# A change to a kernel

A Trainium2 kernel in raw Bass. Each change is traced through the code before it is run; then its result is given, and at the end why.

## The inputs

From the reference program:

~~~python
kernel_name = 'mk_adj_resnorm_d1_adj_r2_ba96ea'
_drawn_inputs = setup_inputs
def setup_inputs(seed: int=0):
    np.random.seed(seed)
    _w = jnp.asarray
    def _rec_inputs():
        import jax
        import jax.numpy as jnp
        _gk = jax.random.key(seed)
        x = 7.22e-05 + 1 * jax.random.normal(jax.random.fold_in(_gk, 1), (128, 64, 512), jnp.float32)
        _a = jax.random.bernoulli(jax.random.fold_in(_gk, 2), 0.0625, (64, 64))
        _a = jnp.logical_or(_a, jnp.eye(64, dtype=bool))
        _af = _a.astype(jnp.float32)
        adj = _af
        return (x, adj)
    x, adj = _rec_inputs()
    def _L0_gnn_setup():
        import jax, jax.numpy as jnp
        import numpy as np
        EPS = 1e-08
        def _row_stochastic_causal(A, causal_mask):
            A = A * causal_mask
            deg = jnp.maximum(A.sum(axis=-1, keepdims=True), EPS)
            return A / deg
        key = jax.random.key(seed)
        k = jax.random.split(key, 5)
        B, N, D = (4, 1024, 512)
        s = 1.0 / np.sqrt(D)
        h = jax.random.normal(k[0], (B, N, D), dtype=jnp.float32)
        W_lang = jax.random.normal(k[1], (D, D), dtype=jnp.float32) * s
        W_grav = jax.random.normal(k[2], (D, D), dtype=jnp.float32) * s
        W_V = jax.random.normal(k[3], (D, D), dtype=jnp.float32) * s
        W_O = jax.random.normal(k[4], (D, D), dtype=jnp.float32) * s
        causal_mask = jnp.tril(jnp.ones((N, N), dtype=jnp.float32))
        gate_logit = jnp.zeros((), jnp.float32)
        log_sigma = jnp.zeros((), jnp.float32)
        return {'h': h, 'causal_mask': causal_mask, 'W_lang': W_lang, 'W_grav': W_grav, 'W_V': W_V, 'W_O': W_O, 'gate_logit': gate_logit, 'log_sigma': log_sigma}
    _L0_gnn_all = _L0_gnn_setup()
    _L0_gnn_in = {k: v for k, v in _L0_gnn_all.items() if k in ('W_lang', 'W_grav', 'W_V', 'W_O', 'gate_logit', 'log_sigma')}
    del _L0_gnn_all
    return {'x': x, 'adj': adj, 'L0_gnn_W_lang': _L0_gnn_in['W_lang'], 'L0_gnn_W_grav': _L0_gnn_in['W_grav'], 'L0_gnn_W_V': _L0_gnn_in['W_V'], 'L0_gnn_W_O': _L0_gnn_in['W_O'], 'L0_gnn_gate_logit': _L0_gnn_in['gate_logit'], 'L0_gnn_log_sigma': _L0_gnn_in['log_sigma']}
def setup_inputs(seed=0):
    import zlib
    import numpy as np
    out = dict(_drawn_inputs(seed))
    spreads = {}
    factors = {}
    for name, (base, spread) in spreads.items():
        noise = np.random.default_rng([zlib.crc32(name.encode()), seed]).standard_normal(out[name].shape)
        drawn = base * np.exp(spread * noise) if base else spread * noise
        out[name] = jnp.asarray(drawn.astype(out[name].dtype))
    for name, factor in factors.items():
        out[name] = (out[name] * factor).astype(out[name].dtype)
    return out
~~~

## The kernel

This version passes the check below. Lines that stand in the diff are not repeated here, as marked.

~~~python
from contextlib import ExitStack
import concourse.bass as bass
from concourse import mybir
from concourse.alu_op_type import AluOpType as ALU
ACT = mybir.ActivationFunctionType
F32 = mybir.dt.float32
F32R = mybir.dt.float32r
AX_X = mybir.AxisListType.X
P = 128
EPS_DEG = 1e-8
EPS_LN = 1e-5
LANG, GRAV = 0, 1
def adj_resnorm(nc, x, adj, w_lang, w_grav, w_v, w_o, gate_logit, log_sigma, out):
    NGRAPH, N, D = x.shape
    DC = D // P
    TILES = 4
    ROWS = TILES * P
    GROUPS = NGRAPH * N // ROWS
    RING = 4
    ZJOBS, VJOBS, TJOBS, OJOBS = 2 * DC, TILES, DC, TILES
    JOBS = ZJOBS + VJOBS + TJOBS + OJOBS
    HI_JOBS = ZJOBS + VJOBS + TJOBS
    SETUP_JOBS = DC + 2 * DC + DC
    assert ROWS == 512 and P == 2 * N and D == 512 and JOBS % RING == 0 and SETUP_JOBS % RING == 0
    assert GROUPS % 2 == 0 and GROUPS >= 4
    x_rows = x.rearrange("(g t a) n d -> g t (a n) d", t=TILES, a=2)
    out_rows = out.rearrange("(g t a) n d -> g t (a n) d", t=TILES, a=2)
    AHEAD = SETUP_JOBS
    def first_job(g):
# ... lines 30 to 37 stand in the diff
        def sem(name):
            return ctx.enter_context(nc.semaphore(name))
        ring = [ctx.enter_context(nc.psum_tensor(f"ring{i}", [P, 512], F32)) for i in range(RING)]
        gram = ctx.enter_context(nc.psum_tensor("gram", [P, TILES, 2, P], F32))
        small = ctx.enter_context(nc.psum_tensor("small", [P, TILES, 2, P], F32))
        ident = sb("ident", [P, P])
        mask = sb("mask", [P, P])
        scal = sb("scal", [P, 9])
# ... lines 46 to 52 stand in the diff
        u_hi = sb("u_hi", [P, 2, DC, D], F32R)
        u_lo = sb("u_lo", [P, 2, DC, D], F32R)
        c_hi = sb("c_hi", [P, DC, D], F32R)
        c_lo = sb("c_lo", [P, DC, D], F32R)
        xs = [sb(f"x{i}", [P, TILES, D]) for i in range(2)]
        hT_hi = [sb(f"hT_hi{i}", [P, DC, ROWS], F32R) for i in range(2)]
        hT_lo = [sb(f"hT_lo{i}", [P, DC, ROWS], F32R) for i in range(2)]
        yT_hi = sb("yT_hi", [P, DC, 2, ROWS], F32R)
# ... lines 61 to 66 stand in the diff
        norm2 = sb("norm2", [P, TILES, 2])
        cols = sb("cols", [P, TILES, 2])
        clamped = sb("clamped", [P, TILES])
        exp_bias = sb("exp_bias", [P, TILES])
        att = sb("att", [P, TILES, 2, P])
        rowsum = sb("rowsum", [P, TILES, 2])
        norm = sb("norm", [P, TILES])
        least_sum = sb("least_sum", [P, TILES, 2])
        deg = sb("deg", [P, TILES, 2])
        deg_r = sb("deg_r", [P, TILES, 2])
        factor = sb("factor", [P, TILES, 2])
        kmat = sb("kmat", [P, TILES, P])
# ... lines 79 to 90 stand in the diff
        consts = sem("consts")
        scalars = sem("scalars")
        sigma_exp = sem("sigma_exp")
        ring_filled = sem("ring_filled")
        hi_written = sem("hi_written")
        ring_drained = sem("ring_drained")
        gram_filled = sem("gram_filled")
        raw_copied = sem("raw_copied")
        rawT_filled = sem("rawT_filled")
        sym_ready = sem("sym_ready")
        diag_ready = sem("diag_ready")
        clamp_ready = sem("clamp_ready")
        cols_ready = sem("cols_ready")
        norm_ready = sem("norm_ready")
        spread_filled = sem("spread_filled")
        lang0_ready = sem("lang0_ready")
        lang_ready = sem("lang_ready")
        dist_ready = sem("dist_ready")
        exp_ready = sem("exp_ready")
        grav_ready = sem("grav_ready")
        sums_ready = sem("sums_ready")
        factor_ready = sem("factor_ready")
        grav_scaled = sem("grav_scaled")
        k_ready = sem("k_ready")
        kT_filled = sem("kT_filled")
        kT_hi_ready = sem("kT_hi_ready")
        kT_lo_ready = sem("kT_lo_ready")
        stats_ready = sem("stats_ready")
        moments_ready = sem("moments_ready")
        var_ready = sem("var_ready")
        rstd_ready = sem("rstd_ready")
        out_ready = sem("out_ready")
        def over_tiles(a):
            return a[:, :].rearrange("p (t m) -> p t m", t=1).to_broadcast([P, TILES, P])
        def groups(eng, first, middle, last):
            first(0, 0)
            with eng.Fori(0, GROUPS // 2 - 1) as pair:
                middle(pair * 2 + 1, 1)
                middle(pair * 2 + 2, 0)
            last(GROUPS - 1, 1)
# ... lines 131 to 142 stand in the diff
                for t in range(TILES):
                    sp.wait_ge(ring_drained, first_job(g) + (ZJOBS + t + 1))
                    src = x_rows[bass.ds(g + 1, 1), t].rearrange("g p d -> (g p) d")
                    sp.dma_start(xs[1 - par][:, t, :], src).then_inc(x_loaded[1 - par], 16)
            def store(g):
                for t in range(TILES):
                    sp.wait_ge(out_ready, g * TILES + (t + 1))
                    dst = out_rows[bass.ds(g, 1), t].rearrange("g p d -> (g p) d")
                    sp.dma_start(dst, res[:, t, :]).then_inc(out_stored, 16)
            def turn(g, par):
                load(g, par)
                store(g - 1)
            groups(sp, lambda g, par: None, turn, lambda g, par: store(g - 1))
            store(GROUPS - 1)
            sp.wait_ge(out_stored, 16 * TILES * GROUPS)
        @block.gpsimd
        def _(pool):
# ... lines 160 to 170 stand in the diff
                pool.dma_start(mask[a * N:(a + 1) * N, a * N:(a + 1) * N], adj).then_inc(small_loaded, 16)
            pool.dma_start(scal[:, 0:1], gate_logit.partition_broadcast(P)).then_inc(small_loaded, 16)
            pool.dma_start(scal[:, 1:2], log_sigma.partition_broadcast(P)).then_inc(small_loaded, 16)
            pool.wait_ge(small_loaded, 64)
            pool.affine_select(out=mask[:, :], in_=mask[:, :], compare_op=ALU.not_equal, fill=0.0,
                               base=0, pattern=[[-1, P]], channel_multiplier=1).then_inc(consts, 1)
            pool.wait_ge(scalars, 8)
            def norms(g):
                pool.wait_ge(diag_ready, g * 8 + 8)
                pool.tensor_tensor(exp_bias[:, :], norm2[:, :, GRAV], exponent_scale[:, :],
                                   ALU.mult).then_inc(cols_ready, 1)
                pool.tensor_copy(cols[:, :, GRAV], norm2[:, :, GRAV]).then_inc(cols_ready, 1)
                pool.tensor_scalar(clamped[:, :], norm2[:, :, LANG], EPS_DEG * EPS_DEG, None,
                                   ALU.max).then_inc(clamp_ready, 1)
                pool.wait_ge(clamp_ready, g + 1)
                pool.tensor_tensor(cols[:, :, LANG], clamped[:, :], minus_half[:, :],
                                   ALU.pow).then_inc(cols_ready, 1)
                pool.tensor_tensor(norm[:, :], clamped[:, :], plus_half[:, :], ALU.pow).then_inc(norm_ready, 1)
# ... lines 189 to 212 stand in the diff
            def take(job):
                if not (isinstance(job, int) and job < RING):
                    pe.wait_ge(ring_drained, job - (RING - 1))
            def split3(psum, pairs):
                n = 0
                for a_hi, a_lo, b_hi, b_lo in pairs:
                    for a, b in ((a_hi, b_hi), (a_hi, b_lo), (a_lo, b_hi)):
                        n += 1
# ... lines 221 to 250 stand in the diff
                    take(job + (off + c))
                    for t in range(TILES):
                        last = pe.transpose(ring[(off + c) % RING][:, t * P:(t + 1) * P],
                                            xs[par][:, t, c * P:(c + 1) * P], ident[:, :])
                    last.then_inc(ring_filled, 1)
            def z_job(job, k, par):
                which, j = divmod(k, DC)
                take(job + k)
                pairs = []
                for i in range(j + 1):
                    pairs.append((u_hi[:, which, i, j * P:(j + 1) * P], u_lo[:, which, i, j * P:(j + 1) * P],
                                  hT_hi[par][:, i, :], hT_lo[par][:, i, :]))
                split3(ring[k % RING][:, :], pairs).then_inc(ring_filled, 1)
            def v_job(job, off, t, par):
                take(job + off)
                tile = slice(t * P, (t + 1) * P)
                split3(ring[off % RING][:, :],
# ... lines 268 to 279 stand in the diff
                pe.wait_ge(raw_copied, g * 2 + 2)
                for t in range(TILES):
                    for w in range(2):
                        last = pe.transpose(small[:, t, w, :], raw[:, t, w, :], ident[:, :])
                last.then_inc(rawT_filled, 1)
            def spread(g):
                pe.wait_ge(cols_ready, g * 3 + 3)
                pe.wait_ge(sym_ready, g + 1)
                for t in range(TILES):
                    for w in range(2):
                        last = pe.transpose(small[:, t, w, :], cols[:, t, w:w + 1].to_broadcast([P, P]), ident[:, :])
                last.then_inc(spread_filled, 1)
            def k_transposes(g):
                pe.wait_ge(k_ready, g * TILES + TILES)
                for t in range(TILES):
                    last = pe.transpose(small[:, t // 2, t % 2, :], kmat[:, t, :], ident[:, :])
                last.then_inc(kT_filled, 1)
            def out_jobs(job, off, g):
                pe.wait_ge(kT_lo_ready, g + 1)
                for t in range(TILES):
                    take(job + (off + t))
                    split3(ring[(off + t) % RING][:, :],
# ... lines 302 to 330 stand in the diff
            set_up_c(2 * DC + TJOBS)
            groups(pe, lambda g, par: turn(g, par, post=False), turn, lambda g, par: turn(g, par, ahead=False))
            k_transposes(GROUPS - 1)
            out_jobs(GROUPS * JOBS + (AHEAD - TJOBS), 0, GROUPS - 1)
        @block.scalar
        def _(act):
            act.wait_ge(small_loaded, 64)
            act.activation(scal[:, 2:3], scal[:, 0:1], ACT.Exp, scale=-1.0).then_inc(sigma_exp, 1)
            act.activation(scal[:, 3:4], scal[:, 1:2], ACT.Exp).then_inc(sigma_exp, 1)
            def hi(job, dst, src, scale=1.0):
                act.wait_ge(ring_filled, job + 1)
                act.activation(dst, src, ACT.Copy, scale=scale).then_inc(hi_written, 1)
            def z_hi(job, k):
                which, j = divmod(k, DC)
                hi(job + k, yT_hi[:, j, which, :], ring[k % RING][:, :])
            def exps(g):
                act.wait_ge(dist_ready, g + 1)
                for t in range(TILES):
                    act.activation(expd[:, t, :], dist[:, t, :], ACT.Exp, bias=exp_bias[:, t:t + 1],
# ... lines 350 to 356 stand in the diff
            def kT_hi_part(g):
# ... lines 358 to 363 stand in the diff
                z_hi(job, 1)
                if post:
                    exps(g - 1)
                z_hi(job, 2)
# ... lines 368 to 392 stand in the diff
                    job = which * DC + i
                    act.wait_ge(ring_filled, job + 1)
                    a = act.activation(u_hi[:, which, i, i * P:(i + 1) * P], bank[:, i * P:(i + 1) * P],
                                       ACT.Copy, scale=0.5)
                    if i < DC - 1:
                        a = act.activation(u_hi[:, which, i, (i + 1) * P:], bank[:, (i + 1) * P:], ACT.Copy)
# ... lines 399 to 410 stand in the diff
        def _(dve):
            def lo(count, dst, src, hi_part):
                dve.wait_ge(hi_written, count)
                dve.tensor_tensor(dst, src, hi_part.bitcast(F32), ALU.subtract).then_inc(ring_drained, 1)
            def z_lo(base, k):
                which, j = divmod(k, DC)
                lo(base + (k + 1), yT_lo[:, j, which, :], ring[k % RING][:, :], yT_hi[:, j, which, :])
            def symmetric(g):
                dve.wait_ge(diag_ready, g * 8 + 8)
                dve.wait_ge(rawT_filled, g + 1)
                dve.tensor_tensor(sym[:, :, :, :], small[:, :, :, :], raw[:, :, :, :],
                                  ALU.add).then_inc(sym_ready, 1)
                dve.wait_ge(sym_ready, g + 1)
                dve.scalar_tensor_tensor(out=lang0[:, :, :], in0=sym[:, :, LANG, :], scalar=0.0,
                                         in1=over_tiles(mask), op0=ALU.max, op1=ALU.mult).then_inc(lang0_ready, 1)
            def diagonals(g):
                dve.wait_ge(raw_copied, g * 2 + 2)
                for t in range(TILES):
                    for w in range(2):
                        dve.tensor_tensor_reduce(sym[:, t, w, :], raw[:, t, w, :], ident[:, :], 2.0, 0.0, ALU.mult,
                                                 ALU.add, norm2[:, t, w:w + 1]).then_inc(diag_ready, 1)
            def distances(g):
                dve.wait_ge(spread_filled, g + 1)
                dve.scalar_tensor_tensor(out=dist[:, :, :], in0=sym[:, :, GRAV, :], scalar=-2.0,
                                         in1=small[:, :, GRAV, :], op0=ALU.mult, op1=ALU.add).then_inc(dist_ready, 1)
                dve.wait_ge(lang0_ready, g + 1)
                dve.tensor_tensor(att[:, :, LANG, :], lang0[:, :, :], small[:, :, LANG, :],
                                  ALU.mult).then_inc(lang_ready, 1)
            def gravity(g):
                dve.wait_ge(exp_ready, g * TILES + TILES)
                dve.scalar_tensor_tensor(out=att[:, :, GRAV, :], in0=expd[:, :, :], scalar=1.0,
                                         in1=over_tiles(mask), op0=ALU.min, op1=ALU.mult).then_inc(grav_ready, 1)
                dve.wait_ge(grav_ready, g + 1)
                dve.wait_ge(lang_ready, g + 1)
                dve.tensor_reduce(rowsum[:, :, :], att[:, :, :, :], AX_X, ALU.add).then_inc(sums_ready, 1)
# ... lines 446 to 451 stand in the diff
                for t in range(TILES):
                    dve.scalar_tensor_tensor(out=kmat[:, t, :], in0=att[:, t, LANG, :],
                                             scalar=factor[:, t, LANG:LANG + 1], in1=grav_s[:, t, :],
                                             op0=ALU.mult, op1=ALU.add).then_inc(k_ready, 1)
            def kT_lo_part(g):
                dve.wait_ge(kT_hi_ready, g + 1)
                dve.tensor_tensor(kT_lo[:, :, :], small[:, 0:2, :, :].rearrange("p t w m -> p (t w) m"),
                                  kT_hi[:, :, :].bitcast(F32), ALU.subtract).then_inc(kT_lo_ready, 1)
            def residual(job, off, g, par):
                if not isinstance(g, int) or g > 0:
                    dve.wait_ge(out_stored, g * (16 * TILES))
                for t in range(TILES):
                    dve.wait_ge(ring_filled, job + (off + t + 1))
                    dve.tensor_tensor(res[:, t, :], ring[(off + t) % RING][:, :], xs[par][:, t, :],
                                      ALU.add).then_inc(ring_drained, 1)
                for t in range(TILES):
                    dve.wait_ge(ring_drained, job + (off + t + 1))
                    dve.bn_stats(stats[:, t, :], res[:, t, :]).then_inc(stats_ready, 1)
            def aggregate():
                for t in range(TILES):
                    dve.bn_aggr(moments[:, t, :], stats[:, t, :]).then_inc(moments_ready, 1)
            def normalise(g):
                dve.wait_ge(rstd_ready, g + 1)
# ... lines 475 to 480 stand in the diff
                z_lo(base, 0)
                if post:
                    distances(g - 1)
                z_lo(base, 1)
                z_lo(base, 2)
                if post:
                    gravity(g - 1)
# ... lines 488 to 523 stand in the diff
            dve.wait_ge(scalars, 2)
            dve.reciprocal(scal[:, 5:6], scal[:, 4:5]).then_inc(scalars, 1)
            dve.reciprocal(scal[:, 8:9], scal[:, 6:7]).then_inc(scalars, 1)
            dve.wait_ge(scalars, 4)
            dve.tensor_scalar(scal[:, 7:8], scal[:, 8:9], -0.5, None, ALU.mult).then_inc(scalars, 1)
            dve.tensor_copy(w_pair[:, :, 0], scal[:, 5:6].to_broadcast([P, TILES])).then_inc(scalars, 1)
            dve.wait_ge(scalars, 6)
# ... lines 531 to 537 stand in the diff
                    dve.wait_ge(hi_written, which * DC + i + 1)
                    d = dve.scalar_tensor_tensor(
                        out=u_lo[:, which, i, i * P:(i + 1) * P], in0=bank[:, i * P:(i + 1) * P], scalar=0.5,
                        in1=u_hi[:, which, i, i * P:(i + 1) * P].bitcast(F32), op0=ALU.mult, op1=ALU.subtract)
                    if i < DC - 1:
                        d = dve.tensor_tensor(u_lo[:, which, i, (i + 1) * P:], bank[:, (i + 1) * P:],
                                              u_hi[:, which, i, (i + 1) * P:].bitcast(F32), ALU.subtract)
# ... lines 545 to 558 stand in the diff
            dve.wait_ge(stats_ready, GROUPS * TILES)
            aggregate()
            normalise(GROUPS - 1)
_INS = ['x', 'adj', 'L0_gnn_W_lang', 'L0_gnn_W_grav', 'L0_gnn_W_V', 'L0_gnn_W_O',
        'L0_gnn_gate_logit', 'L0_gnn_log_sigma']
def kernel(**inputs):
    import numpy as _np
    import concourse.bacc as _bacc
    from concourse import mybir as _mybir
    from concourse.bass_utils import run_bass_kernel_spmd as _run
    nc = _bacc.Bacc("TRN2", target_bir_lowering=False, num_devices=1)
    arrays, args = {}, []
    for name in _INS:
        a = _np.ascontiguousarray(inputs[name])
        if a.ndim == 0:
            a = a.reshape(1)
        arrays[f"in_{name}_dram"] = a
        args.append(nc.dram_tensor(f"in_{name}_dram", a.shape, _mybir.dt.from_np(a.dtype), kind="ExternalInput").ap())
    shape = inputs["x"].shape
    args.append(nc.dram_tensor("out_0_dram", shape, _mybir.dt.float32, kind="ExternalOutput").ap())
    adj_resnorm(nc, *args)
    r = _run(nc, [arrays], core_ids=[0])
    return r.results[0]["out_0_dram"]
~~~

## The check

Each version is built for the chip and then run in the instruction-level simulator with its race detector on. The run must end, and the outputs must be finite and agree with the reference within bounds. A version can fail by a data race, a semaphore race, a deadlock, NaN or inf, wrong values, a read of memory that it has not written, or a refusal by the build. The simulator fills memory that was never written with NaN and refuses most reads of bytes that still belong to an earlier tile.

## Change 1, to the kernel above

~~~diff
--- before.py
+++ after.py
@@ -30,8 +30,6 @@
         return AHEAD + OJOBS if isinstance(g, int) and g == 0 else g * JOBS + AHEAD
     def first_hi(g):
         return g * HI_JOBS + (SETUP_JOBS + TJOBS)
-    def xT_done_job(g):
-        return AHEAD + TJOBS if isinstance(g, int) and g == 0 else g * JOBS + (AHEAD - 1)
     with ExitStack() as ctx:
         def sb(name, shape, dt=F32):
             return ctx.enter_context(nc.sbuf_tensor(name, shape, dt))
@@ -46,7 +44,6 @@
         exponent_scale = sb("exponent_scale", [P, TILES])
         w_pair = sb("w_pair", [P, TILES, 2])
         minus_half = sb("minus_half", [P, TILES])
-        minus_one = sb("minus_one", [P, TILES, 2])
         plus_half = sb("plus_half", [P, TILES])
         ln_eps = sb("ln_eps", [P, TILES])
         w_rows = [sb(f"w_rows{i}", [P, DC, D]) for i in range(4)]
@@ -61,6 +58,9 @@
         yT_lo = sb("yT_lo", [P, DC, 2, ROWS], F32R)
         v_hi = sb("v_hi", [P, TILES, D], F32R)
         v_lo = sb("v_lo", [P, TILES, D], F32R)
+        w_hi = [yT_hi[:, :, i, :] for i in range(2)] + [v_hi[:, :, :]]
+        w_lo = [yT_lo[:, :, i, :] for i in range(2)] + [v_lo[:, :, :]]
+        woT_hi, woT_lo = hT_hi[1], hT_lo[1]
         raw, sym = (w_rows[0][:, 2 * i:2 * i + 2, :].rearrange("p c (a w m) -> p (c a) w m", w=2, m=P)
                     for i in range(2))
         lang0, dist, expd, grav_s = (w_rows[1][:, i, :].rearrange("p (t m) -> p t m", m=P) for i in range(DC))
@@ -79,12 +79,15 @@
         kT_hi = sb("kT_hi", [P, TILES, P], F32R)
         kT_lo = sb("kT_lo", [P, TILES, P], F32R)
         res = sb("res", [P, TILES, D])
-        woT = res
         stats = sb("stats", [P, TILES, 6])
         moments = sb("moments", [P, TILES, 2])
         var_eps = sb("var_eps", [P, TILES])
         rstd = sb("rstd", [P, TILES])
-        w_loaded = [sem(f"w_loaded{i}") for i in range(4)]
+        w_loaded = [[sem(f"w_loaded{i}_{e}") for e in range(DC)] for i in range(2)]
+        wv_loaded = sem("wv_loaded")
+        wo_loaded = sem("wo_loaded")
+        w_hi_ready = sem("w_hi_ready")
+        w_lo_ready = sem("w_lo_ready")
         small_loaded = sem("small_loaded")
         x_loaded = [sem(f"x_loaded{i}") for i in range(2)]
         out_stored = sem("out_stored")
@@ -131,12 +134,13 @@
         block = ctx.enter_context(nc.Block())
         @block.sync
         def _(sp):
-            sp.dma_start(w_rows[0][:, :, :], w_lang.rearrange("(c p) d -> p c d", p=P)).then_inc(w_loaded[0], 16)
-            sp.dma_start(w_rows[1][:, :, :], w_grav.rearrange("(c p) d -> p c d", p=P)).then_inc(w_loaded[1], 16)
+            for which, w in enumerate((w_lang, w_grav)):
+                for e in range(DC):
+                    sp.dma_start(w_rows[which][:, e, :], w[e * P:(e + 1) * P, :]).then_inc(w_loaded[which][e], 16)
             for t in range(TILES):
                 sp.dma_start(xs[0][:, t, :], x_rows[0, t]).then_inc(x_loaded[0], 16)
-            sp.dma_start(w_rows[3][:, :, :], w_o.rearrange("(c p) d -> p c d", p=P)).then_inc(w_loaded[3], 16)
-            sp.dma_start(w_rows[2][:, :, :], w_v.rearrange("(c p) d -> p c d", p=P)).then_inc(w_loaded[2], 16)
+            sp.dma_start(w_rows[3][:, :, :], w_o.rearrange("(c p) d -> p c d", p=P)).then_inc(wo_loaded, 16)
+            sp.dma_start(w_rows[2][:, :, :], w_v.rearrange("(c p) d -> p c d", p=P)).then_inc(wv_loaded, 16)
             for t in range(TILES):
                 sp.dma_start(xs[1][:, t, :], x_rows[1, t]).then_inc(x_loaded[1], 16)
             def load(g, par):
@@ -160,11 +164,10 @@
             pool.memset(ident[:, :], 0.0).then_inc(consts, 1)
             pool.memset(mask[:, :], 0.0).then_inc(consts, 1)
             pool.memset(minus_half[:, :], -0.5).then_inc(consts, 1)
-            pool.memset(minus_one[:, :, :], -1.0).then_inc(consts, 1)
             pool.memset(plus_half[:, :], 0.5).then_inc(consts, 1)
             pool.memset(ln_eps[:, :], EPS_LN).then_inc(consts, 1)
             pool.memset(least_sum[:, :, :], EPS_DEG).then_inc(consts, 1)
-            pool.wait_ge(consts, 7)
+            pool.wait_ge(consts, 6)
             pool.affine_select(out=ident[:, :], in_=ident[:, :], compare_op=ALU.not_equal, fill=1.0,
                                base=0, pattern=[[-1, P]], channel_multiplier=1).then_inc(consts, 1)
             for a in range(2):
@@ -189,24 +192,15 @@
                 pool.wait_ge(norm_ready, g * 2 + 1)
                 pool.tensor_tensor(least_sum[:, :, LANG], norm[:, :], least_sum[:, :, GRAV],
                                    ALU.mult).then_inc(norm_ready, 1)
-            def factors(g):
-                pool.wait_ge(sums_ready, g * 2 + 2)
-                pool.tensor_tensor(deg_r[:, :, :], deg[:, :, :], minus_one[:, :, :],
-                                   ALU.pow).then_inc(factor_ready, 1)
-                pool.wait_ge(factor_ready, g * 2 + 1)
-                pool.tensor_tensor(factor[:, :, :], deg_r[:, :, :], w_pair[:, :, :],
-                                   ALU.mult).then_inc(factor_ready, 1)
             def deviations(g):
                 pool.wait_ge(moments_ready, g * TILES + TILES)
                 pool.tensor_tensor(var_eps[:, :], moments[:, :, 1], ln_eps[:, :], ALU.add).then_inc(var_ready, 1)
                 pool.wait_ge(var_ready, g + 1)
                 pool.tensor_tensor(rstd[:, :], var_eps[:, :], minus_half[:, :], ALU.pow).then_inc(rstd_ready, 1)
             def turn(g, par):
-                factors(g - 1)
                 norms(g)
                 deviations(g - 1)
             groups(pool, lambda g, par: norms(g), turn, turn)
-            factors(GROUPS - 1)
             deviations(GROUPS - 1)
         @block.tensor
         def _(pe):
@@ -221,30 +215,31 @@
                         last = pe.matmul(psum, a, b, start=(n == 1), stop=(n == 3 * len(pairs)))
                 return last
             def set_up_u(job, which):
-                pe.wait_ge(w_loaded[which], 16)
-                w = w_rows[which]
+                w = (w_hi[which], w_lo[which])
                 for i in range(DC):
                     take(job + i)
-                    for e in range(DC):
-                        last = pe.matmul(ring[(job + i) % RING][:, i * P:], w[:, e, i * P:(i + 1) * P],
-                                         w[:, e, i * P:], start=(e == 0), stop=(e == DC - 1))
-                    last.then_inc(ring_filled, 1)
+                for e in range(DC):
+                    pe.wait_ge(w_lo_ready, which * DC + e + 1)
+                    for i in range(DC):
+                        for n, (a, b) in enumerate(((0, 0), (0, 1), (1, 0))):
+                            last = pe.matmul(ring[i][:, i * P:], w[a][:, e, i * P:(i + 1) * P], w[b][:, e, i * P:],
+                                             start=(e == 0 and n == 0), stop=(e == DC - 1 and n == 2))
+                        if e == DC - 1:
+                            last.then_inc(ring_filled, 1)
             def set_up_c(job):
-                pe.wait_ge(w_loaded[3], 16)
+                pe.wait_ge(wo_loaded, 16)
                 for f in range(DC):
                     take(job + f)
                     for e in range(DC):
-                        last = pe.transpose(ring[(job + f) % RING][:, e * P:(e + 1) * P],
+                        last = pe.transpose(ring[f][:, e * P:(e + 1) * P],
                                             w_rows[3][:, e, f * P:(f + 1) * P], ident[:, :])
                     last.then_inc(ring_filled, 1)
-                pe.wait_ge(w_loaded[2], 16)
-                pe.wait_ge(ring_drained, job + DC)
+                pe.wait_ge(w_lo_ready, 3 * DC)
                 for i in range(DC):
-                    take(job + DC + i)
-                    for f in range(DC):
-                        last = pe.matmul(ring[(job + i) % RING][:, :], w_rows[2][:, f, i * P:(i + 1) * P],
-                                         woT[:, f, :], start=(f == 0), stop=(f == DC - 1))
-                    last.then_inc(ring_filled, 1)
+                    pe.wait_ge(ring_drained, job + DC + i)
+                    rows = slice(i * P, (i + 1) * P)
+                    split3(ring[i][:, :], [(w_hi[2][:, f, rows], w_lo[2][:, f, rows], woT_hi[:, f, :], woT_lo[:, f, :])
+                                           for f in range(DC)]).then_inc(ring_filled, 1)
             def x_transposes(job, off, g, par):
                 pe.wait_ge(x_loaded[par], g * (8 * TILES) + 8 * TILES * (2 - par))
                 for c in range(DC):
@@ -268,12 +263,14 @@
                        [(hT_hi[par][:, c, tile], hT_lo[par][:, c, tile], c_hi[:, c, :], c_lo[:, c, :])
                         for c in range(DC)]).then_inc(ring_filled, 1)
             def grams(job, g, par):
-                pe.wait_ge(ring_drained, job + ZJOBS)
                 for t in range(TILES):
                     tile = slice(t * P, (t + 1) * P)
-                    last = split3(gram[:, t, :, :],
-                                  [(hT_hi[par][:, c, tile], hT_lo[par][:, c, tile],
-                                    yT_hi[:, c, :, tile], yT_lo[:, c, :, tile]) for c in range(DC)])
+                    for c in range(DC):
+                        if t == 0 and c >= DC - 2:
+                            pe.wait_ge(ring_drained, job + (ZJOBS - DC + 1 + c))
+                        for n, (a, b) in enumerate(((hT_hi, yT_hi), (hT_hi, yT_lo), (hT_lo, yT_hi))):
+                            last = pe.matmul(gram[:, t, :, :], a[par][:, c, tile], b[:, c, :, tile],
+                                             start=(c == 0 and n == 0), stop=(c == DC - 1 and n == 2))
                     if t % 2:
                         last.then_inc(gram_filled, 1)
             def raw_transposes(g):
@@ -302,29 +299,26 @@
                            [(kT_hi[:, t, :], kT_lo[:, t, :], v_hi[:, t, :], v_lo[:, t, :])]).then_inc(ring_filled, 1)
             def turn(g, par, post=True, ahead=True):
                 job = first_job(g)
-                pe.wait_ge(ring_drained, xT_done_job(g))
-                for k in range(6):
+                for k in range(ZJOBS):
                     z_job(job, k, par)
                 if post:
                     k_transposes(g - 1)
-                z_job(job, 6, par)
-                z_job(job, 7, par)
+                grams(job, g, par)
                 off = ZJOBS
                 if post:
                     out_jobs(job, off, g - 1)
                     off += OJOBS
-                grams(job, g, par)
                 v_job(job, off, 0, par)
                 raw_transposes(g)
                 v_job(job, off + 1, 1, par)
+                if not ahead:
+                    spread(g)
                 v_job(job, off + 2, 2, par)
-                off += 3
+                v_job(job, off + 3, 3, par)
                 if ahead:
-                    x_transposes(job, off, g + 1, 1 - par)
-                    off += TJOBS
-                spread(g)
-                v_job(job, off, 3, par)
-            pe.wait_ge(consts, 8)
+                    x_transposes(job, off + VJOBS, g + 1, 1 - par)
+                    spread(g)
+            pe.wait_ge(consts, 7)
             set_up_u(0, LANG)
             set_up_u(DC, GRAV)
             x_transposes(2 * DC, 0, 0, 0)
@@ -350,7 +344,6 @@
                                    scale=scal[:, 7:8]).then_inc(exp_ready, 1)
             def grav_scale(g):
                 act.wait_ge(factor_ready, g * 2 + 2)
-                act.wait_ge(grav_ready, g + 1)
                 for t in range(TILES):
                     act.activation(grav_s[:, t, :], att[:, t, GRAV, :], ACT.Copy,
                                    scale=factor[:, t, GRAV:GRAV + 1]).then_inc(grav_scaled, 1)
@@ -358,6 +351,9 @@
                 act.wait_ge(kT_filled, g + 1)
                 act.activation(kT_hi[:, :, :], small[:, 0:2, :, :].rearrange("p t w m -> p (t w) m"),
                                ACT.Copy).then_inc(kT_hi_ready, 1)
+            def v_his(job, off, tiles):
+                for t in tiles:
+                    hi(job + (off + t), v_hi[:, t, :], ring[(off + t) % RING][:, :])
             def turn(g, par, post=True, ahead=True):
                 job = first_job(g)
                 z_hi(job, 0)
@@ -368,25 +364,27 @@
                 z_hi(job, 3)
                 if post:
                     grav_scale(g - 1)
-                z_hi(job, 4)
-                z_hi(job, 5)
+                for k in range(DC, ZJOBS):
+                    z_hi(job, k)
                 if post:
                     kT_hi_part(g - 1)
-                z_hi(job, 6)
-                z_hi(job, 7)
-                off = ZJOBS + (OJOBS if post else 0)
                 for b in range(2):
                     act.wait_ge(gram_filled, g * 2 + (b + 1))
                     act.activation(raw[:, 2 * b:2 * b + 2, :, :], gram[:, 2 * b:2 * b + 2, :, :],
                                    ACT.Copy).then_inc(raw_copied, 1)
-                for t in range(3):
-                    hi(job + (off + t), v_hi[:, t, :], ring[(off + t) % RING][:, :])
-                off += 3
+                off = ZJOBS + (OJOBS if post else 0)
                 if ahead:
+                    v_his(job, off, range(TILES))
                     for c in range(DC):
-                        hi(job + (off + c), hT_hi[1 - par][:, c, :], ring[(off + c) % RING][:, :])
-                    off += TJOBS
-                hi(job + off, v_hi[:, 3, :], ring[off % RING][:, :])
+                        hi(job + (off + VJOBS + c), hT_hi[1 - par][:, c, :], ring[(off + c) % RING][:, :])
+                else:
+                    v_his(job, off, (0, 1))
+                    exps(g)
+                    v_his(job, off, (2, 3))
+            for which in range(2):
+                for e in range(DC):
+                    act.wait_ge(w_loaded[which][e], 16)
+                    act.activation(w_hi[which][:, e, :], w_rows[which][:, e, :], ACT.Copy).then_inc(w_hi_ready, 1)
             for which in range(2):
                 for i in range(DC):
                     bank = ring[i % RING]
@@ -399,12 +397,14 @@
                     a.then_inc(hi_written, 1)
             for c in range(DC):
                 hi(2 * DC + c, hT_hi[0][:, c, :], ring[c % RING][:, :])
+            act.wait_ge(wv_loaded, 16)
+            for e in range(DC):
+                act.activation(w_hi[2][:, e, :], w_rows[2][:, e, :], ACT.Copy).then_inc(w_hi_ready, 1)
             for f in range(DC):
-                hi(3 * DC + f, woT[:, f, 0:D // 2], ring[f % RING][:, 0:D // 2])
+                hi(3 * DC + f, woT_hi[:, f, :], ring[f % RING][:, :])
             for i in range(DC):
                 hi(4 * DC + i, c_hi[:, i, :], ring[i % RING][:, :])
             groups(act, lambda g, par: turn(g, par, post=False), turn, lambda g, par: turn(g, par, ahead=False))
-            exps(GROUPS - 1)
             grav_scale(GROUPS - 1)
             kT_hi_part(GROUPS - 1)
         @block.vector
@@ -446,6 +446,11 @@
                 dve.wait_ge(norm_ready, g * 2 + 2)
                 dve.wait_ge(sums_ready, g * 2 + 1)
                 dve.tensor_tensor(deg[:, :, :], rowsum[:, :, :], least_sum[:, :, :], ALU.max).then_inc(sums_ready, 1)
+                dve.wait_ge(sums_ready, g * 2 + 2)
+                dve.reciprocal(deg_r[:, :, :], deg[:, :, :]).then_inc(factor_ready, 1)
+                dve.wait_ge(factor_ready, g * 2 + 1)
+                dve.tensor_tensor(factor[:, :, :], deg_r[:, :, :], w_pair[:, :, :],
+                                  ALU.mult).then_inc(factor_ready, 1)
             def combine(g):
                 dve.wait_ge(factor_ready, g * 2 + 2)
                 dve.wait_ge(grav_scaled, g * TILES + TILES)
@@ -475,6 +480,9 @@
                 for t in range(TILES):
                     dve.tensor_scalar(res[:, t, :], res[:, t, :], moments[:, t, 0:1], rstd[:, t:t + 1],
                                       ALU.subtract, ALU.mult).then_inc(out_ready, 1)
+            def v_los(base, off, tiles):
+                for t in tiles:
+                    lo(base + (ZJOBS + t + 1), v_lo[:, t, :], ring[(off + t) % RING][:, :], v_hi[:, t, :])
             def turn(g, par, post=True, ahead=True):
                 job = first_job(g)
                 base = first_hi(g)
@@ -488,36 +496,32 @@
                 z_lo(base, 3)
                 if post:
                     combine(g - 1)
-                z_lo(base, 4)
-                z_lo(base, 5)
+                for k in range(DC, ZJOBS):
+                    z_lo(base, k)
+                off = ZJOBS
                 if post:
                     kT_lo_part(g - 1)
-                z_lo(base, 6)
-                z_lo(base, 7)
-                off = ZJOBS
-                if post:
                     residual(job, off, g - 1, 1 - par)
                     off += OJOBS
                     dve.wait_ge(stats_ready, g * TILES)
-                n = ZJOBS
                 diagonals(g)
                 if post:
                     aggregate()
-                lo(base + (n + 1), v_lo[:, 0, :], ring[off % RING][:, :], v_hi[:, 0, :])
+                v_los(base, off, (0,))
                 symmetric(g)
-                lo(base + (n + 2), v_lo[:, 1, :], ring[(off + 1) % RING][:, :], v_hi[:, 1, :])
+                v_los(base, off, (1,))
+                if not ahead:
+                    distances(g)
                 if post:
                     normalise(g - 1)
-                lo(base + (n + 3), v_lo[:, 2, :], ring[(off + 2) % RING][:, :], v_hi[:, 2, :])
-                off += 3
-                n += 3
+                v_los(base, off, (2,))
+                if not ahead:
+                    gravity(g)
+                v_los(base, off, (3,))
                 if ahead:
                     for c in range(DC):
-                        lo(base + (n + c + 1), hT_lo[1 - par][:, c, :], ring[(off + c) % RING][:, :],
+                        lo(base + (ZJOBS + VJOBS + c + 1), hT_lo[1 - par][:, c, :], ring[(off + c) % RING][:, :],
                            hT_hi[1 - par][:, c, :])
-                    off += TJOBS
-                    n += TJOBS
-                lo(base + (n + 1), v_lo[:, 3, :], ring[off % RING][:, :], v_hi[:, 3, :])
             dve.wait_ge(sigma_exp, 2)
             dve.tensor_scalar(scal[:, 4:5], scal[:, 2:3], 1.0, None, ALU.add).then_inc(scalars, 1)
             dve.tensor_tensor(scal[:, 6:7], scal[:, 3:4], scal[:, 3:4], ALU.mult).then_inc(scalars, 1)
@@ -531,7 +535,12 @@
             dve.tensor_scalar(w_pair[:, :, 1], w_pair[:, :, 0], -1.0, 1.0, ALU.mult, ALU.add).then_inc(scalars, 1)
             dve.wait_ge(scalars, 7)
             dve.tensor_copy(exponent_scale[:, :], scal[:, 7:8].to_broadcast([P, TILES])).then_inc(scalars, 1)
-            dve.wait_ge(consts, 9)
+            for which in range(2):
+                for e in range(DC):
+                    dve.wait_ge(w_hi_ready, which * DC + e + 1)
+                    dve.tensor_tensor(w_lo[which][:, e, :], w_rows[which][:, e, :],
+                                      w_hi[which][:, e, :].bitcast(F32), ALU.subtract).then_inc(w_lo_ready, 1)
+            dve.wait_ge(consts, 8)
             for which in range(2):
                 for i in range(DC):
                     bank = ring[i % RING]
@@ -545,14 +554,15 @@
                     d.then_inc(ring_drained, 1)
             for c in range(DC):
                 lo(2 * DC + c + 1, hT_lo[0][:, c, :], ring[c % RING][:, :], hT_hi[0][:, c, :])
+            for e in range(DC):
+                dve.wait_ge(w_hi_ready, 2 * DC + e + 1)
+                dve.tensor_tensor(w_lo[2][:, e, :], w_rows[2][:, e, :], w_hi[2][:, e, :].bitcast(F32),
+                                  ALU.subtract).then_inc(w_lo_ready, 1)
             for f in range(DC):
-                dve.wait_ge(hi_written, 3 * DC + f + 1)
-                dve.tensor_copy(woT[:, f, D // 2:], ring[f % RING][:, D // 2:]).then_inc(ring_drained, 1)
+                lo(3 * DC + f + 1, woT_lo[:, f, :], ring[f % RING][:, :], woT_hi[:, f, :])
             for i in range(DC):
                 lo(4 * DC + i + 1, c_lo[:, i, :], ring[i % RING][:, :], c_hi[:, i, :])
             groups(dve, lambda g, par: turn(g, par, post=False), turn, lambda g, par: turn(g, par, ahead=False))
-            distances(GROUPS - 1)
-            gravity(GROUPS - 1)
             combine(GROUPS - 1)
             kT_lo_part(GROUPS - 1)
             residual(GROUPS * JOBS + (AHEAD - TJOBS), 0, GROUPS - 1, 1)
~~~

### Trace

1. The hunks, in order.
 - `xT_done_job` and `minus_one` go.
 - `w_hi`/`w_lo` become views of `yT_hi`/`yT_lo` and `v_hi`/`v_lo`. `woT_hi`/`woT_lo` become `hT_hi[1]`/`hT_lo[1]`, and the `res` alias goes.
 - The weight semaphores are split: `w_loaded[which][e]`, `wv_loaded`, `wo_loaded`, `w_hi_ready`, `w_lo_ready`.
 - The sync queue loads the two first weights by row chunk.
 - Pool loses one memset and `factors`. The consts counts become 6, 7 and 8.
 - `set_up_u` runs e outside i on hi/lo pairs, and `set_up_c` uses split operands.
 - `grams` waits per chunk, and its place moves to just after the z jobs.
 - The PE turn puts v3 ahead of the x transposes. For the last group, spread comes between v1 and v2.
 - ACT and DVE follow that order. Reciprocal and factor move into `gravity`. Weight splitting is added on both engines.

2. Constants: DC=4, ZJOBS=8, JOBS=20, HI_JOBS=16, AHEAD=16, GROUPS=16. Setup fills jobs 0..3 and 4..7 (u), 8..11 (x), 12..15 (woT) and 16..19 (c), 20 in all. `first_job(0)`=20 and `first_hi(0)`=20. Group 0 uses 8+4+4=16 jobs and ends at 36=`first_job(1)`. Group 1 uses 20 and ends at 56. The counts agree.

3. Consts. Six memsets, then the ident select gives 7 and the mask select gives 8. PE waits for 7 and reads ident; DVE waits for 8. Both match.

4. `set_up_u`. Each `ring[i]` is [P,512] fp32, one bank. Do four open groups clear each other? `start` occurs at e=0, n=0 in each bank separately. The Trainium skill's PSUM page limits the clear to the bank written, so they do not. For GRAV, `take(4+i)` reaches `ring_drained` >= 4, so all four banks are free. The operands: ACT writes `w_hi`, DVE writes `w_lo` after `w_hi_ready`, and PE waits `w_lo_ready` >= which*4+e+1. Both views are F32R, written by producers of that dtype.

5. Aliases. `yT_hi` holds w_hi until group 0's z_hi, which waits `ring_filled` >= 21, past every setup matmul. `hT_hi[1]` is overwritten from group 0's x jobs, after the c matmuls. `v_hi` is overwritten after job 28. The `raw` view of `w_rows[0]` is first written after `gram_filled`. All are closed by those waits.

6. `set_up_c(12)`. It waits `w_lo_ready` >= 12. The wait `ring_drained` >= 16+i gives, at i=0, all of woT_lo drained; at i=1 it asks for 17, which c job 0 supplies. No cycle appears.

7. `factors` on DVE. `w_pair` column 1 raises scalars to 7, which DVE itself waits for. Each dependent step waits: sums_ready 2g+2, then factor_ready 2g+1. Does Pool's `norms(g)` overwrite `least_sum` under `deg(g-1)`? It waits `diag_ready` of g, which DVE issues after `gravity(g-1)` has waited for `sums_ready`. That is ordered.

8. The removed wait on `xT_done_job`. The x jobs are now the last four, job-4..job-1. z_job k=0 reads chunk 0 only, and `take(job)` waits job-3, chunk 0 drained. k=1 waits job-2 and reads chunks 0 and 1; k=3 waits job and reads all four. The triangular loop `range(j + 1)` fits exactly, so this removal holds.

9. The moved `grams` wait. The old line asked `ring_drained` >= job+8 before any gram matmul. The new one is:
`if t == 0 and c >= DC - 2: pe.wait_ge(ring_drained, job + (ZJOBS - DC + 1 + c))`
It gives job+7 at c=2 and job+8 at c=3. What does chunk c need? `yT_hi[:, c, :, tile]` covers both LANG (k=c) and GRAV (k=4+c), so the drained count must be job+5+c: job+5 at c=0 and job+6 at c=1. Neither gets a wait here.

10. Could earlier waits on PE supply job+5 and job+6? The last z job calls `take(job + 7)`, which waits for `job + 7 - 3` = job+4. That frees its bank, last used by k=3, and says nothing of k=4 or k=5. In group 0, job=20: the wait is 24, while k=4 drains as number 25 and k=5 as number 26. With `post=False`, grams follow at once. The first gram matmul reads `hT_hi[0][:, 0, tile]` and `yT_hi[:, 0, :, tile]`, whose GRAV half is written by ACT's `z_hi(job, 4)`; the third reads it again with `hT_lo`. The second reads `yT_lo[:, 0, GRAV]`, written by DVE's `z_lo(base, 4)`. No semaphore joins these writes to the reads.

11. Does a middle trip differ? For g=1 `k_transposes(0)` waits `k_ready` >= 4. DVE runs `combine(0)` after `z_lo(base, 3)` and before `for k in range(DC, ZJOBS)`, so that wait proves only k=3. Immediately afterwards PE starts grams while DVE still has z_lo 4 to do. The `kT_lo_ready` wait in `out_jobs` would cover all the z jobs, but it now follows `grams`. The gap is there in every group. PE's own matmul order gives no order against ACT or DVE writes to SBUF.

12. The remaining places. hi/lo counts: v uses base+9..12 and hT base+13..16, the same order on ACT. Ring slots are t and c with off 8 or 12. Last trip: spread(15) follows v1, DVE does distances after v1, ACT exps after v1, and v2/v3 need only the out jobs drained. No cycle. `small` is reused by raw transposes after `out_jobs` has waited `kT_lo_ready`. SBUF shrinks by `minus_one`.

13. Weighing: nothing in setup fails, and the reordered queues neither lock nor miscount. The one fault is the partial wait in `grams`: chunks 0 and 1 read the GRAV half of `yT_hi`/`yT_lo` with only job+4 proven. It is met first in group 0, as an unordered write and read of SBUF on every schedule. Stale values could follow, but the race detector should report first. The forecast is a data race.

Verdict before the run: it fails with a data race (chance of passing: 4 in 100).

### Result

The version failed with a data race.

~~~text
RaceCondition: Single-core race (core 0)
READ(yT_hi) without proper synchronization with prior op WRITE(yT_hi) which is Activation instruction #45, but this READ is only synchronized with Activation instructions through #44.
Prior Instruction I-1673 : ACT Activation wait:S[ring_filled]>=25 out=[dt.float32r@yT_hi_set+512:[[4096, 128], [1, 512]]] in=[dt.float32@ring0_set:[[512, 128], [1, 512]], 0, 1, 0] func=ActivationFunctionType.Copy  update:S[hi_written]++1
Current Instruction I-622 :  PE Matmult out=[dt.float32@gram_set:[[1024, 128], [1, 256]]] in=[dt.float32r@yT_hi_set:[[4096, 128], [512, 2], [1, 128]], dt.float32r@hT_hi0_set:[[2048, 128], [1, 128]]] start_tensor_calc=True stop_tensor_calc=False tile_size=(128, 128) tile_position=(0, 0) 
~~~

## Trying a fix

Step 10 found it. The message's ACT write, `yT_hi_set+512` after `ring_filled` >= 25, is group 0's `z_hi(job, 4)`, #45. PE's `take(job + 7)` proves 24 drained, hence only #44. The guard `c >= DC - 2` must go, so each chunk takes its wait.

~~~diff
--- before.py
+++ after.py
@@ -267,5 +267,5 @@
                     tile = slice(t * P, (t + 1) * P)
                     for c in range(DC):
-                        if t == 0 and c >= DC - 2:
+                        if t == 0:
                             pe.wait_ge(ring_drained, job + (ZJOBS - DC + 1 + c))
                         for n, (a, b) in enumerate(((hT_hi, yT_hi), (hT_hi, yT_lo), (hT_lo, yT_hi))):
~~~

Chunks 0 to 3 now wait for job+5 to job+8, exactly their GRAV drains, and each drain follows its ACT write. `k_transposes` is issued before these waits, and the engines finish all z jobs before waiting for anything from `grams`, so no cycle appears. No count or space changes. The remaining risk is a second race or a wrong value hidden behind the first message; the recounted aliases and ring slots show none. Chance of passing: 91 in 100.

The patched version passed the check.

The pass confirms that a wait at every chunk of t=0 removes the reported race; the patched version was not run on a chip. It cures the fault: each wait is for the drain that its chunk needs, and none is for more. Chunks 0 and 1 lose only an unsafe early start, while the per-chunk overlap and the moved `grams` stay. No other place needs mending in the printed lines.

## Why change 1 failed

Before the change, one wait for `job + ZJOBS` ahead of the loop covered all eight z jobs. `ring_drained` is raised by the DVE subtract that writes `yT_lo` after `hi_written`, so one count proves both halves.

A chip would be exposed too: the Trainium skill's architecture page says that engines run in parallel and are ordered only by semaphores, so PE could read stale SBUF.

The trace in hindsight. The forecast was right, and steps 9 and 10 decided it. One detail of step 8 is false for group 0: there the last four jobs before `first_job(0)` are the c jobs 16 to 19, and the x jobs are 8 to 11. `take(20)` waits for `ring_drained` >= 17, which covers them, so the closure stands. The missing order on `yT_lo` and for chunk 1 follows from the same count, but the message does not show it. The patched version leaves the `xT_done_job` wait removed and passes, which supports step 8's closure. The pass likewise supports the setup and queue-order closures of steps 4 to 7 and 12 in the simulator, though no run tested any of those hunks alone.

To carry over. When one wait ahead of a consumer loop is split per chunk, compute for each chunk the last producer job it reads, including the second half of an operand that spans two job series. Compare that with the highest count the engine has already waited for, remembering that a ring-slot wait lags by the ring depth.
